# A change to a kernel

A Trainium2 kernel in raw Bass. Each change is traced through the code before it is run; then its result is given, and at the end why.

## The inputs

The reference program's inputs, by name, type and shape:

~~~text
L0_attn_x: float32 [16, 512, 128]
L0_attn_Wq: float32 [128, 128]
L0_attn_Wk: float32 [32, 128]
L0_attn_Wv: float32 [32, 128]
L0_attn_Wo: float32 [128, 128]
L0_attn_q_gain: float32 [16]
L0_attn_pair_mix: float32 [8, 2, 2]
L0_ffn_router_w: float32 [8, 128]
L0_ffn_w_gate: float32 [8, 256, 128]
L0_ffn_w_up: float32 [8, 256, 128]
L0_ffn_w_down: float32 [8, 128, 256]
~~~

## The kernel

This version passes the check below. Parts that the changes do not touch are left out, as marked.

~~~python
from contextlib import ExitStack
import concourse.bass as bass
import numpy as np
from concourse import mybir
F32 = mybir.dt.float32
F32R = mybir.dt.float32r
BF16 = mybir.dt.bfloat16
I32 = mybir.dt.int32
U32 = mybir.dt.uint32
ALU = mybir.AluOpType
ACT = mybir.ActivationFunctionType
AX = mybir.AxisListType
P = 128
SEQS, SEQ = 16, 512
DIM, HEADS, KV, HD = 128, 16, 4, 8
J = HEADS // KV
WIN = 32
CH = P // WIN
TPS = SEQ // P
NT = SEQS * TPS
TOK = SEQS * SEQ
QF, KF = HEADS * HD, KV * HD
RF = QF + KF
PF = 2 * RF + KF
EXP, FF = 8, 256
CAP = TOK + P
SLACK = EXP * (P - 1) // P
NB = 2 * NT + SLACK + 1
JITTER = 2.0 * 0.01
RT_OPS = 17
SPARE = 8
ROWS = EXP * CAP + SPARE * P
CELLS = SEQS * EXP
U = 8
RMS_EPS, LN_EPS = 1e-6, 1e-5
# ... lines 36 to 42 stand in the diff
class At:
    def __init__(self, i, c):
        self.i, self.c = i, c
    def live(self, n):
        return not isinstance(self.i, int) or 0 <= U * self.i + self.c < n
    @property
    def n(self):
        return self.i * U + self.c
    def mod(self, m):
        return self.c % m
    def per(self, m):
        return self.i * (U // m) + self.c // m
def wait(eng, sem, value):
    if not isinstance(value, int) or value > 0:
        eng.wait_ge(sem, value)
def apart(eng, passed):
    eng.sem_inc(passed, 1)
def run(eng, chain, per, q, at=0):
    count = [at]
    def link(ins):
        count[0] += 1
        ins.then_inc(chain, 1)
        eng.wait_ge(chain, q * per + count[0])
    return link
def steps(eng, total, pro, end, body):
    for s in range(pro):
        body(lambda lag, s=s: At(s // U, s % U - lag))
    with eng.Fori(pro // U, end // U) as i:
        for u in range(U):
            body(lambda lag, u=u: At(i, u - lag))
    for s in range(end, total):
        body(lambda lag, s=s: At(s // U, s % U - lag))
def kernel_body(nc, x, w_proj, rope, gain, wo_self, wo_pair, mix_self, mix_pair, w_router,
# ... lines 76 to 79 left out
    v_dram = nc.dram_tensor("v_rows", (TOK, KF), F32, kind="Internal").ap()
    x_v = x.rearrange("(t p) d -> p t d", p=P)
    out_v = out.rearrange("(t p) d -> p t d", p=P)
    with ExitStack() as ctx:
        def sb(name, shape, dt=F32):
            return ctx.enter_context(nc.sbuf_tensor(name, shape, dt))
        def sem(name):
            return ctx.enter_context(nc.semaphore(name))
        wp = sb("wp", [P, PF])
# ... lines 89 to 92 left out
        wor, wo = sb("wor", [P, DIM]), sb("wo", [P, DIM])
        wr = sb("wr", [P, EXP])
# ... lines 95 to 108 stand in the diff
        ln1, rs1, nb1 = sb("ln1", [P, 2, TPS]), sb("rs1", [P, 2, TPS]), sb("nb1", [P, 2, TPS])
        st2, mv2 = sb("st2", [P, TPS, 6]), sb("mv2", [P, 2, TPS, 2])
        ln2, rs2, nb2 = sb("ln2", [P, 2, TPS]), sb("rs2", [P, 2, TPS]), sb("nb2", [P, 2, TPS])
        xh, xhT = sb("xh", [P, 4, DIM]), sb("xhT", [P, 4, P])
        sq, ss = sb("sq", [P, 4, RF]), sb("ss", [P, 4, RF // HD])
        lnr, rr = sb("lnr", [P, 4, RF // HD]), sb("rr", [P, 4, RF // HD])
# ... lines 115 to 122 stand in the diff
        y, yT = sb("y", [P, 2, QF]), sb("yT", [P, 2, P])
        xn2, xn2T = sb("xn2", [P, 8, DIM]), sb("xn2T", [P, TPS, P])
        lg, dd = sb("lg", [P, TPS, EXP]), sb("dd", [P, 2, TPS, EXP])
        ab, ff = sb("ab", [P, TPS, EXP]), sb("ff", [P, 2, TPS, EXP])
        m12, ee = sb("m12", [P, 2, TPS]), sb("ee", [P, 2, TPS, EXP])
        iw, mi = sb("iw", [P, TPS, EXP]), sb("mi", [P, TPS])
        oh, ms = sb("oh", [P, 2, 2, TPS, EXP]), sb("ms", [P, TPS, EXP])
        keep, sums = sb("keep", [P, 2, TPS, EXP]), sb("sums", [P, 2, TPS])
        both = sb("both", [P, 2, TPS, EXP], BF16)
# ... lines 132 to 141 left out
        past = sb("past", [P, SEQS, 2 * TPS, 2 * EXP])
# ... lines 143 to 149 stand in the diff
        ga = sb("ga", [P, 8, 2, DIM])
        acc, oo = sb("acc", [P, 2, DIM]), sb("oo", [P, 4, DIM])
        chb = ctx.enter_context(nc.psum_tensor("chb", [P, CH, 512], F32))
        pp, pv, tp, pm = (ctx.enter_context(nc.psum_tensor(n, [P, 512], F32))
                          for n in ("pp", "pv", "tp", "pm"))
        tp16 = tp[0:2 * CH * KV, P:P + P // 2].bitcast(BF16)
        LG, PREF, TOT = P, P + TPS * EXP, P + 2 * TPS * EXP
        c_attn, c_moe, c_mem, c_tab, c_zero = (sem(n) for n in (
            "const_attn", "const_moe", "const_mem", "const_tab", "const_zero"))
        passed = sem("passed")
        x_in, v_saved, v_in = sem("x_in"), sem("v_saved"), sem("v_in")
        chain, rt_chain, rk_chain, tb_chain = (sem(n) for n in ("dve_chain", "rt_chain", "rk_chain", "tb_chain"))
        rec_ok, mh_ok, acc_ok = sem("rec_ok"), sem("mh_ok"), sem("acc_ok")
        ln1_stats, act_ln, rstd1, nb1_ok = sem("ln1_stats"), sem("act_ln"), sem("rstd1"), sem("nb1_ok")
        ln2_stats, rstd2, nb2_ok = sem("ln2_stats"), sem("rstd2"), sem("nb2_ok")
        xh_ok, tx_done, xhT_ok, proj_done = sem("xh_ok"), sem("tx_done"), sem("xhT_ok"), sem("proj_done")
        sq_ok, v_ok, t12_ok, ss_ok, rms_ok = (sem(n) for n in ("sq_ok", "v_ok", "t12_ok", "ss_ok", "rms_ok"))
        t3_ok, t4_ok, tr_ok, kprev_ok = sem("t3_ok"), sem("t4_ok"), sem("tr_ok"), sem("kprev_ok")
        kbd_ok, kbdr_ok, qr_ok, smax_done = sem("kbd_ok"), sem("kbdr_ok"), sem("qr_ok"), sem("smax_done")
        max_ok, mm_ok, tm_done, stm_ok = sem("max_ok"), sem("mm_ok"), sem("tm_done"), sem("stm_ok")
        st_done, exp_ok, pv_done, nd_ok, y_ok = (sem(n) for n in ("st_done", "exp_ok", "pv_done", "nd_ok", "y_ok"))
        ty_done, yT_ok, wo_done, x2_ok = sem("ty_done"), sem("yT_ok"), sem("wo_done"), sem("x2_ok")
        xn2_ok, tx2_done, xn2T_ok, lg_done = sem("xn2_ok"), sem("tx2_done"), sem("xn2T_ok"), sem("lg_done")
        lg_read, dd_ok, ee_ok, both_ok = sem("lg_read"), sem("dd_ok"), sem("ee_ok"), sem("both_ok")
        rank_done, rank_read, slot_ok = sem("rank_done"), sem("rank_read"), sem("slot_ok")
        scat = [sem(f"scattered{n}") for n in range(2)]
        cols_ok, colsT_done, tabs_ok, tail_ok, tail_in = (sem(n) for n in (
            "cols_ok", "colsT_done", "tabs_ok", "tail_ok", "tail_in"))
# ... lines 178 to 180 left out
        ht_done, hT_ok, dn_done, yb_ok = sem("ht_done"), sem("hT_ok"), sem("dn_done"), sem("yb_ok")
# ... lines 182 to 188 stand in the diff
        def _(sp):
# ... lines 190 to 226 left out
            sp.wait_ge(tail_in, EXP * 16)
            sp.wait_ge(c_zero, SPARE * 16)
            for n in range(2):
# ... lines 230 to 236 stand in the diff
                sp.dma_start(xb[:, b.mod(4), :], xs_dram[bass.ds(at, P), :])\
# ... lines 238 to 242 left out
            def slot(at, only=None):
                b = at(B_LOAD)
                if b.live(NB):
                    load(b)
                b = at(B_STORE)
                if b.live(NB):
                    store(b)
# ... lines 250 to 254 left out
            def turn(i, first=None, second=None):
                for u in range(U):
                    slot(lambda lag, u=u: At(i, u - lag))
                    if u == 2 and second is not None:
                        store_out(second * TPS + 2, 1)
                    if u == 6 and first is not None:
                        store_out(first * TPS, 0)
# ... lines 262 to 277 left out
        def _(act):
# ... lines 279 to 289 left out
            def step(at):
# ... lines 291 to 296 left out
                if t.live(NT):
                    r = t.mod(4)
                    act.wait_ge(ss_ok, t.n + 1)
                    nc.scalar.activation(lnr[:, r, :], ss[:, r, :], ACT.Ln, bias=HD * RMS_EPS).then_inc(act_ln, 1)
# ... lines 301 to 307 stand in the diff
                    if r > 0:
                        nc.scalar.copy(qk[0:WIN, r, RF:RF + KF], qk[P - WIN:P, r - 1, QF:RF])
                    for c in range(CH - 1):
# ... lines 311 to 320 stand in the diff
                    act.wait_ge(proj_done, t.n + 1)
                    wait(act, ss_ok, t.n - 3)
                    nc.scalar.activation(sq[:, t.mod(4), :], pp[:, 0:RF], ACT.Square).then_inc(sq_ok, 1)
# ... lines 324 to 327 left out
                if t.live(NT):
                    v, par = t.mod(4), t.mod(8) // 4
                    act.wait_ge(nb1_ok, t.per(4) + 1)
# ... lines 331 to 345 stand in the diff
                    if t.live(NT) and t.mod(4) == u:
                        par, q = t.mod(8) // 4, t.per(4)
                        act.wait_ge(stats, 2 * (q + 1))
                        nc.scalar.activation(ln[:, par, :], mv[:, par, :, 1], ACT.Ln, bias=LN_EPS).then_inc(done, 1)
                        act.wait_ge(done, 2 * q + 1)
                        nc.scalar.activation(rs[:, par, :], ln[:, par, :], ACT.Exp, scale=-0.5).then_inc(done, 1)
# ... lines 352 to 371 stand in the diff
                    act.wait_ge(nb2_ok, t.per(4) + 1)
                    wait(act, scat[par], t.per(8) * 2 * TPS * 16)
                    for v in range(TPS):
# ... lines 375 to 380 stand in the diff
                    wait(act, lg_done, t.per(4))
                    nc.scalar.copy(xn2T[:, :, :], tp[:, :].rearrange("p (v n) -> p v n", v=TPS)).then_inc(xn2T_ok, 1)
            act.wait_ge(c_mem, 1)
            steps(act, NT + L_SCAT + 1, PRO, NT, step)
            def slot(at):
                b = at(B_BT)
                if b.live(NB):
                    act.wait_ge(bt_done, b.n + 1)
                    wait(act, gu_done, b.n - 3)
                    nc.scalar.copy(xbT[:, b.mod(4), :], bt_ps[b.mod(2)][:, 0:P]).then_inc(xbT_ok, 1)
                b = at(B_HT)
                if b.live(NB):
                    act.wait_ge(ht_done, b.n + 1)
                    wait(act, dn_done, b.n - 3)
                    nc.scalar.copy(hT[:, b.mod(4), :], chb[:, 2 + b.mod(2), 0:FF]).then_inc(hT_ok, 1)
                b = at(B_GU)
                if b.live(NB):
                    act.wait_ge(gu_done, b.n + 1)
                    wait(act, h_ok, b.n - 1)
                    nc.scalar.activation(sil[:, b.mod(2), :], chb[:, b.mod(2), 0:FF], ACT.Silu).then_inc(sil_ok, 1)
# ... lines 401 to 403 left out
        def _(pe):
# ... lines 405 to 436 stand in the diff
                    m = both[:, t.mod(8) // 4, :, :]
# ... lines 438 to 444 left out
                    for v in range(TPS):
# ... lines 446 to 513 stand in the diff
                        for half in range(2):
                            for c in range(CH):
# ... lines 516 to 524 left out
                                last = nc.tensor.matmul(pv[c * WIN:(c + 1) * WIN, what * P:(what + 1) * P], lhs,
                                                        pT[:, t.mod(2), c, half * P:(half + 1) * P],
                                                        start=(half == 0), stop=(half == 1 or first),
                                                        tile_position=(0, c * WIN))
                    last.then_inc(pv_done, 1)
                t = at(L_TX2)
                if t.live(NT) and t.mod(4) == 3:
                    par = t.mod(8) // 4
                    pe.wait_ge(xn2_ok, t.per(4) + 1)
# ... lines 534 to 542 stand in the diff
                    pe.wait_ge(xn2T_ok, t.per(4) + 1)
                    if b.live(NT):
                        pe.wait_ge(x2_ok, b.n + 1)
                    for v in range(TPS):
# ... lines 547 to 552 stand in the diff
                last = nc.tensor.transpose(pm[0:1, n * P:(n + 1) * P], cols[:, n:n + 1], ident[:, :])
# ... lines 554 to 562 stand in the diff
                    pe.wait_ge(xbT_ok, b.n + 1)
                    wait(pe, h_ok, b.n - 1)
                    nc.tensor.matmul(chb[:, b.mod(2), :], xbT[:, b.mod(4), :], wgu[:, e, :],
                                     start=True, stop=True).then_inc(gu_done, 1)
                b = at(B_HT)
                if b.live(NB):
                    pe.wait_ge(h_ok, b.n + 1)
                    wait(pe, hT_ok, b.n - 1)
                    for k in range(2):
                        last = nc.tensor.transpose(chb[:, 2 + b.mod(2), k * P:(k + 1) * P],
                                                   h[:, b.mod(4), k * P:(k + 1) * P], ident[:, :])
                    last.then_inc(ht_done, 1)
                b = at(B_BT)
                if b.live(NB):
                    pe.wait_ge(xb_in[b.mod(4)], (b.per(4) + 1) * 16)
                    wait(pe, xbT_ok, b.n - 1)
                    nc.tensor.transpose(bt_ps[b.mod(2)][:, 0:P], xb[:, b.mod(4), :], ident[:, :]).then_inc(bt_done, 1)
                b = at(B_DN)
                if b.live(NB):
                    e = expert(b)
                    pe.wait_ge(hT_ok, b.n + 1)
                    wait(pe, yb_ok, b.n - 1)
                    for k in range(2):
# ... lines 586 to 592 stand in the diff
            nc.vector.memset(zero[:, :], 0.0).then_inc(chain, 1)
# ... lines 594 to 604 left out
            def stats(st, mv, t0, par, done, q):
                for v in range(TPS):
                    last = nc.vector.bn_stats(st[:, v, :], xa[:, t0 + v, :])
                last.then_inc(done, 1)
                dve.wait_ge(done, 2 * q + 1)
                apart(dve, passed)
                for v in range(TPS):
                    last = nc.vector.bn_aggr(mv[:, par, v, :], st[:, v, :])
                last.then_inc(done, 1)
# ... lines 614 to 620 stand in the diff
# ... lines 621 to 624 left out
                link(nc.vector.tensor_tensor(oh[:, par, k, :, :], iw[:, :, :], over_experts(mi[:, :]), ALU.is_equal))
# ... lines 626 to 634 stand in the diff
                link(nc.vector.tensor_reduce(m12[:, 0, :], lg[:, :, :], AX.X, ALU.max))
# ... lines 636 to 640 left out
                wait(dve, ee_ok, q)
                nc.vector.tensor_tensor(dd[:, 1, :, :], ms[:, :, :], over_experts(m12[:, 1, :]), ALU.subtract)\
# ... lines 643 to 648 stand in the diff
                                                    in1=dd[:, :, :, :], op0=ALU.mult, op1=ALU.add))
            def weigh(t):
                q, par = t.per(4), t.mod(8) // 4
                link = run(dve, rt_chain, RT_OPS, q, RT_OPS - 3)
                dve.wait_ge(ee_ok, q + 1)
                link(nc.vector.scalar_tensor_tensor(out=keep[:, :, :, :], in0=ff[:, :, :, :], scalar=0.0,
# ... lines 655 to 663 stand in the diff
                dve.wait_ge(rank_done, q + 1)
# ... lines 665 to 673 left out
# ... lines 674 to 679 stand in the diff
# ... lines 680 to 685 left out
                    nc.vector.tensor_tensor(y[:, t.mod(2), :].rearrange("p (h d) -> p h d", d=HD),
                                            nd[:, 0:P].rearrange("p (h d) -> p h d", d=HD),
                                            rec[:, :].unsqueeze(2).to_broadcast([P, HEADS, HD]), ALU.mult)\
                      .then_inc(y_ok, 1)
# ... lines 690 to 733 stand in the diff
# ... lines 734 to 746 left out
                for lag, u, mv, rs, nb, ready, done in ((1, 0, mv1, rs1, nb1, rstd1, nb1_ok),
                                                        (L_NB2, 3, mv2, rs2, nb2, rstd2, nb2_ok)):
                    t = at(lag)
                    if t.live(NT) and t.mod(4) == u:
                        par = t.mod(8) // 4
# ... lines 752 to 768 stand in the diff
# ... lines 769 to 803 left out
            link(nc.vector.scalar_tensor_tensor(out=low[0][:, EXP:CELLS], in0=nblk[:, 0:CELLS - EXP], scalar=0.0,
# ... lines 805 to 811 stand in the diff
            nc.vector.scalar_tensor_tensor(out=shifts_v[:, :, 0], in0=least[:, :], scalar=float(P), in1=first_slot,
# ... lines 813 to 820 left out
            def slot(at):
                b = at(B_GU)
                if b.live(NB):
                    dve.wait_ge(sil_ok, b.n + 1)
                    wait(dve, ht_done, b.n - 3)
                    nc.vector.tensor_tensor(h[:, b.mod(4), :], sil[:, b.mod(2), :], chb[:, b.mod(2), FF:2 * FF],
                                            ALU.mult).then_inc(h_ok, 1)
                b = at(B_DN)
                if b.live(NB):
                    dve.wait_ge(dn_done, b.n + 1)
                    wait(dve, yb_out[b.mod(4)], b.per(4) * 16)
                    nc.vector.tensor_copy(yb[:, b.mod(4), :], dn_ps[b.mod(2)][:, 0:DIM]).then_inc(yb_ok, 1)
# ... lines 833 to 842 left out
            def turn(i, m=None, half=0):
                for u in range(U):
                    slot(lambda lag, u=u: At(i, u - lag))
                    if m is not None and u % 2:
                        combine(m, half * TPS + u // 2)
# ... lines 848 to 865 left out
        def _(pool):
            def step(at):
# ... lines 868 to 879 stand in the diff
                    pool.wait_ge(t12_ok, t.n + 1)
                    nc.gpsimd.tensor_tensor(t3[:, r, :], t1[:, r, :], t2[:, r, :], ALU.add).then_inc(t3_ok, 1)
# ... lines 882 to 932 left out
    wq, wk, wv, wo = (a["L0_attn_" + n] for n in ("Wq", "Wk", "Wv", "Wo"))
# ... lines 934 to 946 left out
def _constants():
# ... lines 948 to 953 left out
    rope = np.stack([np.concatenate([np.tile(m, (1, HEADS)), np.tile(m, (1, KV)) * HD ** 0.5], 1)
# ... lines 955 to 960 stand in the diff
    smq[:WIN] = np.tile(np.eye(WIN), (1, J))
    smk[:WIN] = np.concatenate([np.tile(cur, (1, KV)), np.tile(old, (1, KV))], 1)
    stsel = np.zeros((P, CH, KV, WIN))
# ... lines 964 to 968 left out
    stmask[:WIN] = np.stack([np.tile(cur.T, (1, J)), np.tile(old.T, (1, J))], 1)
    cell_e = np.tile(np.arange(EXP), SEQS)
# ... lines 971 to 981 stand in the diff
        "stmask_in": stmask.astype(bfloat16),
# ... lines 983 to 1001 left out
~~~

## The check

Each version is built for the chip and then run in the instruction-level simulator with its race detector on. The run must end, and the outputs must be finite and agree with the reference within bounds. A version can fail by a data race, a semaphore race, a deadlock, NaN or inf, wrong values, a read of memory that it has not written, or a refusal by the build. The simulator fills memory that was never written with NaN and refuses most reads of bytes that still belong to an earlier tile.

## Change 1, to the kernel above

~~~diff
--- before.py
+++ after.py
@@ -36,7 +36,7 @@
 NEG = -1.7e38
 assert NB % U == 0 and KF == WIN and QF == P
 (L_XHAT, L_PROJ, L_RMS, L_TR, L_KBD, L_SMAX, L_ST, L_PV, L_OUT) = (2, 3, 4, 5, 6, 7, 8, 9, 10)
-(L_LN2, L_NB2, L_XN2, L_TX2, L_RT, L_RANK, L_SCAT) = (10, 11, 12, 13, 14, 15, 19)
+(L_WO, L_NB2, L_XN2, L_TX2, L_RT, L_RANK, L_SCAT) = (11, 12, 13, 14, 15, 16, 20)
 PRO = 24
 (B_LOAD, B_BT, B_GU, B_HT, B_DN, B_STORE) = (0, 2, 3, 4, 5, 6)
 C_FIRST = 4
@@ -95,14 +95,14 @@
         wgu = sb("wgu", [P, EXP, 2 * FF])
         wdn = sb("wdn", [P, EXP, 2, DIM])
         ident, ident16 = sb("ident", [P, P]), sb("ident16", [P, P], BF16)
-        kvmask = sb("kvmask", [P, KV, WIN])
+        kvmask = sb("kvmask", [P, 2, KV, WIN])
         oneblk = sb("oneblk", [P, KF])
         smq, smk = sb("smq", [P, P], BF16), sb("smk", [P, 2 * P], BF16)
         stsel = sb("stsel", [P, CH, P], BF16)
         stmov = sb("stmov", [P, 2, 2, P], BF16)
         tri = sb("tri", [P, 2, P], BF16)
         region = sb("region", [P, EXP])
-        cells = sb("cells", [P, 2 * CELLS + 2 + EXP])
+        cells = sb("cells", [P, 2 * CELLS + 2 + EXP + NB])
         zero = sb("zero", [P, DIM])
         xa = sb("xa", [P, NT, DIM])
         st1, mv1 = sb("st1", [P, TPS, 6]), sb("mv1", [P, 2, TPS, 2])
@@ -115,8 +115,8 @@
         t1, t2, t3, t4 = (sb(f"t{n}", [P, 4, RF]) for n in range(1, 5))
         vtok, vext = sb("vtok", [P, 8, KF]), sb("vext", [P, 8, CH, KF])
         qk = sb("qk", [P, 4, QF + 2 * KF])
-        kbd = sb("kbd", [P, 4, 2, KV, WIN])
-        kbdr, qr = sb("kbdr", [P, 4, 2, KV, WIN], F32R), sb("qr", [P, 4, QF], F32R)
+        kbd = sb("kbd", [P, 4, 2, 2, KV, WIN])
+        kbdr, qr = sb("kbdr", [P, 4, 2, 2, KV, WIN], F32R), sb("qr", [P, 4, QF], F32R)
         mx, mm = sb("mx", [P, 2, CH * KV]), sb("mm", [P, 2, 2, CH * KV], BF16)
         pT = sb("pT", [P, 2, CH, 2 * P])
         nd, rec = sb("nd", [P, 2 * P]), sb("rec", [P, HEADS])
@@ -143,7 +143,9 @@
         row_all = sb("row_all", [P, NT, 2], U32)
         off, delta = sb("off", [P, CELLS + 1]), sb("delta", [P, CELLS])
         ind, cols = sb("ind", [P, 4, CELLS]), sb("cols", [P, 4])
-        tabs, tail = sb("tabs", [1, 4, P], I32), sb("tail", [1, EXP], I32)
+        tabs, tail = sb("tabs", [1, 2 * P], I32), sb("tail", [1, EXP], I32)
+        digits, packed = sb("digits", [1, NB // U, U]), sb("packed", [1, NB // U], I32)
+        summed = sb("summed", [1, NB // U])
         xb, xbT = sb("xb", [P, 4, DIM]), sb("xbT", [P, 4, P])
         sil, h, hT = sb("sil", [P, 2, FF]), sb("h", [P, 4, FF]), sb("hT", [P, 4, FF])
         yb = sb("yb", [P, 4, DIM])
@@ -182,7 +184,6 @@
         limits_ok, row_chain, comb_ok = sem("limits_ok"), sem("row_chain"), sem("comb_ok")
         gath = [sem(f"gathered{n}") for n in range(2 * TPS)]
         stored = [sem(f"stored{n}") for n in range(2)]
-        tabs_flat = tabs[:, :, :].rearrange("a b c -> a (b c)")
         bt_ps, dn_ps = (tp, pm), (pp, pv)
         block = ctx.enter_context(nc.Block())
         @block.sync
@@ -230,7 +231,7 @@
                 sp.wait_ge(scat[n], NT * 16)
             sp.wait_ge(tabs_ok, 1)
             def addr(b):
-                return sp.value_load(tabs_flat[0:1, bass.ds(b, 1)], min_val=0, max_val=ROWS - P)
+                return sp.value_load(tabs[0:1, bass.ds(b, 1)], min_val=0, max_val=ROWS - P)
             def load(b):
                 at = addr(b.n)
                 wait(sp, bt_done, b.n - 3)
@@ -301,7 +302,7 @@
                     act.wait_ge(act_ln, t.n + 1)
                     wait(act, t4_ok, t.n - 3)
                     nc.scalar.activation(rr[:, r, :], lnr[:, r, :], ACT.Exp, scale=-0.5).then_inc(rms_ok, 1)
-                t = at(L_TR)
+                t = at(L_KBD)
                 if t.live(NT):
                     r = t.mod(4)
                     act.wait_ge(tr_ok, t.n + 1)
@@ -311,10 +312,8 @@
                         last = nc.scalar.copy(qk[(c + 1) * WIN:(c + 2) * WIN, r, RF:RF + KF],
                                               qk[c * WIN:(c + 1) * WIN, r, QF:RF])
                     last.then_inc(kprev_ok, 1)
-                t = at(L_KBD)
-                if t.live(NT):
-                    act.wait_ge(tr_ok, t.n + 1)
-                    wait(act, smax_done, t.n - 3)
+                if t.live(NT):
+                    wait(act, smax_done, 2 * t.n - 6)
                     nc.scalar.copy(qr[:, t.mod(4), :], qk[:, t.mod(4), 0:QF]).then_inc(qr_ok, 1)
                 t = at(L_PROJ)
                 if t.live(NT):
@@ -331,15 +330,10 @@
                     wait(act, tx_done, t.n - 3)
                     nc.scalar.activation(xh[:, v, :], xa[:, t.n, :], ACT.Identity, scale=rs1[:, par, v:v + 1],
                                          bias=nb1[:, par, v:v + 1]).then_inc(xh_ok, 1)
-                t = at(L_OUT)
-                if t.live(NT):
-                    act.wait_ge(ty_done, t.n + 1)
-                    wait(act, wo_done, t.n - 1)
-                    nc.scalar.copy(yT[:, t.mod(2), :], tp[:, 2 * P:3 * P]).then_inc(yT_ok, 1)
-                t = at(L_RT)
-                if t.live(NT) and t.mod(4) == 3:
-                    act.wait_ge(dd_ok, t.per(4) + 1)
-                    nc.scalar.activation(ee[:, :, :, :], dd[:, :, :, :], ACT.Exp).then_inc(ee_ok, 1)
+                t = at(L_KBD)
+                if t.live(NT):
+                    act.wait_ge(kbd_ok, t.n + 1)
+                    nc.scalar.copy(kbdr[:, t.mod(4), :, :, :, :], kbd[:, t.mod(4), :, :, :, :]).then_inc(kbdr_ok, 1)
                 for lag, u, stats, mv, ln, rs, done in ((1, 0, ln1_stats, mv1, ln1, rs1, rstd1),
                                                         (L_NB2, 3, ln2_stats, mv2, ln2, rs2, rstd2)):
                     t = at(lag)
@@ -352,20 +346,27 @@
                 t = at(L_ST)
                 if t.live(NT):
                     r = t.mod(2)
-                    act.wait_ge(st_done, t.n + 1)
                     wait(act, pv_done, t.n - 1)
-                    if t.mod(4) == 0:
-                        nc.scalar.activation(pT[:, r, 0, 0:P], chb[:, 0, 0:P], ACT.Exp)
-                        nc.scalar.activation(pT[:, r, 1, :], chb[:, 1, 0:2 * P], ACT.Exp)
-                    else:
-                        nc.scalar.activation(pT[:, r, 0:2, :], chb[:, 0:2, 0:2 * P], ACT.Exp)
-                    nc.scalar.activation(pT[:, r, 2:4, :], chb[:, 2:4, 0:2 * P], ACT.Exp).then_inc(exp_ok, 1)
+                    for half in range(2):
+                        act.wait_ge(st_done, 2 * t.n + half + 1)
+                        if t.mod(4) == 0 and half == 0:
+                            nc.scalar.activation(pT[:, r, 0, 0:P], chb[:, 0, 0:P], ACT.Exp)
+                            last = nc.scalar.activation(pT[:, r, 1, :], chb[:, 1, 0:2 * P], ACT.Exp)
+                        else:
+                            two = slice(2 * half, 2 * half + 2)
+                            last = nc.scalar.activation(pT[:, r, two, :], chb[:, two, 0:2 * P], ACT.Exp)
+                        last.then_inc(exp_ok, 1)
                 t = at(L_SMAX)
                 if t.live(NT):
                     act.wait_ge(tm_done, t.n + 1)
-                    wait(act, st_done, t.n - 1)
+                    wait(act, st_done, 2 * t.n - 2)
                     nc.scalar.copy(stmov[0:2 * CH * KV, t.mod(2), :, :],
                                    tp16.unsqueeze(1).to_broadcast([2 * CH * KV, 2, P])).then_inc(stm_ok, 1)
+                t = at(L_OUT)
+                if t.live(NT):
+                    act.wait_ge(ty_done, t.n + 1)
+                    wait(act, wo_done, t.n - 1)
+                    nc.scalar.copy(yT[:, t.mod(2), :], tp[:, 2 * P:3 * P]).then_inc(yT_ok, 1)
                 t = at(L_XN2)
                 if t.live(NT) and t.mod(4) == 3:
                     par = t.mod(8) // 4
@@ -375,6 +376,10 @@
                         last = nc.scalar.activation(xn2[:, TPS * par + v, :], xa[:, t.n - 3 + v, :], ACT.Identity,
                                                     scale=rs2[:, par, v:v + 1], bias=nb2[:, par, v:v + 1])
                     last.then_inc(xn2_ok, 1)
+                t = at(L_RT)
+                if t.live(NT) and t.mod(4) == 3:
+                    act.wait_ge(dd_ok, t.per(4) + 1)
+                    nc.scalar.activation(ee[:, :, :, :], dd[:, :, :, :], ACT.Exp).then_inc(ee_ok, 1)
                 t = at(L_TX2)
                 if t.live(NT) and t.mod(4) == 3:
                     act.wait_ge(tx2_done, t.per(4) + 1)
@@ -405,32 +410,75 @@
             pe.wait_ge(c_attn, 20 * 16)
             pe.wait_ge(c_mem, 3)
             def step(at):
+                t = at(L_SMAX)
+                if t.live(NT):
+                    r = t.mod(4)
+                    pe.wait_ge(kbdr_ok, t.n + 1)
+                    pe.wait_ge(qr_ok, t.n + 1)
+                    for pair in range(2):
+                        wait(pe, exp_ok, 2 * t.n - 3 + pair)
+                        rows = slice(pair * 2 * WIN, (pair + 1) * 2 * WIN)
+                        both_chunks = [(c, P if r == 0 and c == 0 else 2 * P) for c in (2 * pair, 2 * pair + 1)]
+                        for c, w in both_chunks:
+                            nc.tensor.matmul(chb[:, c, 0:w], smq[:, :], smk[:, 0:w], start=True, stop=False)
+                        for c, w in both_chunks:
+                            k = kbdr[rows, r, c % 2, :, :, :].rearrange("p a b c -> p (a b c)")
+                            last = nc.tensor.matmul(chb[:, c, 0:w], qr[rows, r, :], k[:, 0:w],
+                                                    start=False, stop=True)
+                        last.then_inc(smax_done, 1)
                 t = at(L_PROJ)
                 if t.live(NT):
                     pe.wait_ge(xh_ok, t.n + 1)
+                    b = at(L_OUT + 1)
+                    if b.live(NT):
+                        pe.wait_ge(yT_ok, b.n + 1)
                     b = at(L_SMAX + 1)
                     if b.live(NT):
                         pe.wait_ge(stm_ok, b.n + 1)
                     nc.tensor.transpose(tp[:, 0:P], xh[:, t.mod(4), :], ident[:, :]).then_inc(tx_done, 1)
-                t = at(L_SMAX)
+                t = at(L_WO)
+                if t.live(NT):
+                    pe.wait_ge(yT_ok, t.n + 1)
+                    b = at(L_RANK + 1)
+                    if b.live(NT) and b.mod(4) == 3:
+                        pe.wait_ge(rank_read, b.per(4) + 1)
+                    b = at(L_RT)
+                    if b.live(NT) and b.mod(4) == 3:
+                        pe.wait_ge(lg_read, b.per(4) + 1)
+                    nc.tensor.matmul(pm[:, 0:DIM], yT[:, t.mod(2), :], wo[:, :], start=True, stop=True)\
+                      .then_inc(wo_done, 1)
+                t = at(L_PROJ)
+                if t.live(NT):
+                    pe.wait_ge(xhT_ok, t.n + 1)
+                    wait(pe, t12_ok, t.n)
+                    nc.tensor.matmul(pp[:, 0:PF], xhT[:, t.mod(4), :], wp[:, :], start=True, stop=True)\
+                      .then_inc(proj_done, 1)
+                t = at(L_ST)
                 if t.live(NT):
                     r = t.mod(4)
-                    pe.wait_ge(kbdr_ok, t.n + 1)
-                    pe.wait_ge(qr_ok, t.n + 1)
-                    wait(pe, exp_ok, t.n - 1)
-                    width = [P if r == 0 and c == 0 else 2 * P for c in range(CH)]
-                    for c in range(CH):
-                        nc.tensor.matmul(chb[:, c, 0:width[c]], smq[:, :], smk[:, 0:width[c]], start=True, stop=False)
-                    for c in range(CH):
-                        rows = slice(c * WIN, (c + 1) * WIN)
-                        k = kbdr[rows, r, :, :, :].rearrange("p a b c -> p (a b c)")
-                        last = nc.tensor.matmul(chb[:, c, 0:width[c]], qr[rows, r, :], k[:, 0:width[c]],
-                                                start=False, stop=True)
-                    last.then_inc(smax_done, 1)
+                    pe.wait_ge(stm_ok, t.n + 1)
+                    mov = stmov[:, t.mod(2), :, :].rearrange("p a b -> p (a b)")
+                    k = kbd[:, r, :, :, :, :].rearrange("p n a b c -> p n a (b c)")
+                    for pair in range(2):
+                        b = at(L_SMAX)
+                        if b.live(NT):
+                            pe.wait_ge(max_ok, 2 * b.n + pair + 1)
+                        else:
+                            wait(pe, exp_ok, 2 * t.n - 1 + pair)
+                        rows = slice(pair * 2 * WIN, (pair + 1) * 2 * WIN)
+                        both_chunks = [(c, 1 if r == 0 and c == 0 else 2) for c in (2 * pair, 2 * pair + 1)]
+                        for c, halves in both_chunks:
+                            nc.tensor.matmul(chb[:, c, 0:halves * P], stsel[:, c, :], mov[:, 0:halves * P],
+                                             start=True, stop=False)
+                        for c, halves in both_chunks:
+                            for half in range(halves):
+                                last = nc.tensor.matmul(chb[:, c, half * P:(half + 1) * P], k[rows, c % 2, half, :],
+                                                        qk[rows, r, 0:QF], start=False, stop=(half == halves - 1))
+                        last.then_inc(st_done, 1)
                 t = at(L_RANK)
                 if t.live(NT) and t.mod(4) == 3:
                     pe.wait_ge(both_ok, t.per(4) + 1)
-                    b = at(L_OUT + 1)
+                    b = at(L_WO)
                     if b.live(NT):
                         pe.wait_ge(x2_ok, b.n + 1)
                     pref = pm[:, PREF:PREF + TPS * EXP].rearrange("p (v e) -> p v e", v=TPS)
@@ -446,68 +494,22 @@
                         last = nc.tensor.matmul(pm[:, TOT:TOT + EXP], tri[:, 1, :], m[:, v, :], start=False,
                                                 stop=(v == TPS - 1), skip_group_check=True)
                     last.then_inc(rank_done, 1)
-                t = at(L_PROJ)
-                if t.live(NT):
-                    pe.wait_ge(xhT_ok, t.n + 1)
-                    wait(pe, t12_ok, t.n)
-                    nc.tensor.matmul(pp[:, 0:PF], xhT[:, t.mod(4), :], wp[:, :], start=True, stop=True)\
-                      .then_inc(proj_done, 1)
-                t = at(L_OUT)
-                if t.live(NT):
-                    pe.wait_ge(y_ok, t.n + 1)
+                t = at(L_SMAX)
+                if t.live(NT):
+                    pe.wait_ge(mm_ok, t.n + 1)
                     b = at(L_PROJ)
                     if b.live(NT):
                         pe.wait_ge(xhT_ok, b.n + 1)
                     else:
-                        b = at(L_SMAX + 1)
+                        b = at(L_OUT + 1)
                         if b.live(NT):
-                            pe.wait_ge(stm_ok, b.n + 1)
-                    nc.tensor.transpose(tp[:, 2 * P:3 * P], y[:, t.mod(2), :], ident[:, :]).then_inc(ty_done, 1)
-                t = at(L_ST)
-                if t.live(NT):
-                    r = t.mod(4)
-                    pe.wait_ge(stm_ok, t.n + 1)
-                    pe.wait_ge(kbd_ok, t.n + 1)
-                    b = at(L_SMAX)
-                    if b.live(NT):
-                        pe.wait_ge(max_ok, b.n + 1)
-                    mov = stmov[:, t.mod(2), :, :].rearrange("p a b -> p (a b)")
-                    k = kbd[:, r, :, :, :].rearrange("p a b c -> p a (b c)")
-                    for c in range(CH):
-                        w = P if r == 0 and c == 0 else 2 * P
-                        nc.tensor.matmul(chb[:, c, 0:w], stsel[:, c, :], mov[:, 0:w], start=True, stop=False)
-                    for half in range(2):
-                        for c in range(CH):
-                            if half == 1 and c == 0 and r == 0:
-                                continue
-                            rows = slice(c * WIN, (c + 1) * WIN)
-                            last = nc.tensor.matmul(chb[:, c, half * P:(half + 1) * P], k[rows, half, :],
-                                                    qk[rows, r, 0:QF], start=False,
-                                                    stop=(half == 1 or (c == 0 and r == 0)))
-                    last.then_inc(st_done, 1)
-                t = at(L_OUT)
-                if t.live(NT):
-                    pe.wait_ge(yT_ok, t.n + 1)
-                    b = at(L_RANK)
-                    if b.live(NT) and b.mod(4) == 3:
-                        pe.wait_ge(rank_read, b.per(4) + 1)
-                    b = at(L_RT)
-                    if b.live(NT) and b.mod(4) == 3:
-                        pe.wait_ge(lg_read, b.per(4) + 1)
-                    nc.tensor.matmul(pm[:, 0:DIM], yT[:, t.mod(2), :], wo[:, :], start=True, stop=True)\
-                      .then_inc(wo_done, 1)
-                t = at(L_SMAX)
-                if t.live(NT):
-                    pe.wait_ge(mm_ok, t.n + 1)
-                    b = at(L_OUT)
-                    if b.live(NT):
-                        pe.wait_ge(yT_ok, b.n + 1)
+                            pe.wait_ge(yT_ok, b.n + 1)
                     nc.tensor.transpose(tp16, mm[:, t.mod(2), :, :].rearrange("p a b -> p (a b)"), ident16[:, :])\
                       .then_inc(tm_done, 1)
                 t = at(L_PV)
                 if t.live(NT):
                     r = t.mod(8)
-                    pe.wait_ge(exp_ok, t.n + 1)
+                    pe.wait_ge(exp_ok, 2 * t.n + 2)
                     pe.wait_ge(v_in, (t.per(4) + 1) * KV * 16)
                     wait(pe, nd_ok, t.n)
                     for what in range(2):
@@ -534,9 +536,10 @@
                     b = at(L_SMAX)
                     if b.live(NT):
                         pe.wait_ge(stm_ok, b.n + 1)
-                    b = at(L_OUT)
+                    b = at(L_OUT + 1)
                     if b.live(NT):
                         pe.wait_ge(yT_ok, b.n + 1)
+                    b = at(L_WO)
                     for v in range(TPS):
                         last = nc.tensor.transpose(tp[:, v * P:(v + 1) * P], xn2[:, TPS * par + v, :], ident[:, :])
                     last.then_inc(tx2_done, 1)
@@ -547,6 +550,19 @@
                         last = nc.tensor.matmul(pm[:, LG + v * EXP:LG + (v + 1) * EXP], xn2T[:, v, :], wr[:, :],
                                                 start=True, stop=True)
                     last.then_inc(lg_done, 1)
+                t = at(L_OUT)
+                if t.live(NT):
+                    pe.wait_ge(y_ok, t.n + 1)
+                    b = at(L_SMAX)
+                    if b.live(NT):
+                        pe.wait_ge(stm_ok, b.n + 1)
+                    b = at(L_TX2)
+                    if b.live(NT) and b.mod(4) == 3:
+                        pe.wait_ge(xn2T_ok, b.per(4) + 1)
+                    b = at(L_OUT + 1)
+                    if b.live(NT):
+                        pe.wait_ge(yT_ok, b.n + 1)
+                    nc.tensor.transpose(tp[:, 2 * P:3 * P], y[:, t.mod(2), :], ident[:, :]).then_inc(ty_done, 1)
             steps(pe, NT + L_SCAT + 1, PRO, NT, step)
             pe.wait_ge(cols_ok, 1)
             for n in range(4):
@@ -554,9 +570,11 @@
             last.then_inc(colsT_done, 1)
             pe.wait_ge(tabs_ok, 1)
             pe.wait_ge(c_moe, 32)
-            def expert(b):
-                return pe.value_load(tabs_flat[0:1, bass.ds(b.n + 2 * P, 1)], min_val=0, max_val=EXP - 1)
-            def slot(at):
+            def experts(i):
+                return pe.value_load(packed[0:1, bass.ds(i, 1)], min_val=0, max_val=EXP ** U - 1)
+            def slot(at, words):
+                def expert(b):
+                    return words[b.c // U] // EXP ** b.mod(U) % EXP
                 b = at(B_GU)
                 if b.live(NB):
                     e = expert(b)
@@ -586,7 +604,13 @@
                         last = nc.tensor.matmul(dn_ps[b.mod(2)][:, 0:DIM], hT[:, b.mod(4), k * P:(k + 1) * P],
                                                 wdn[:, e, k, :], start=(k == 0), stop=(k == 1))
                     last.then_inc(dn_done, 1)
-            steps(pe, NB + B_STORE, U, NB, slot)
+            def turn(i, words, upto=U):
+                for u in range(upto):
+                    slot(lambda lag, u=u: At(i, u - lag), words)
+            turn(0, {0: experts(0)})
+            with pe.Fori(1, NB // U) as i:
+                turn(i, {-1: experts(i - 1), 0: experts(i)})
+            turn(NB // U, {-1: experts(NB // U - 1)}, B_STORE)
         @block.vector
         def _(dve):
             nc.vector.memset(qk[:, :, :], 0.0).then_inc(chain, 1)
@@ -614,7 +638,8 @@
             first_slot = cells[:, 0:CELLS]
             step_expert = cells[:, CELLS:2 * CELLS]
             block_no = cells[:, 2 * CELLS:2 * CELLS + 2]
-            order = cells[:, 2 * CELLS + 2:]
+            powers = cells[0:1, 2 * CELLS + 2 + EXP:]
+            order = cells[:, 2 * CELLS + 2:2 * CELLS + 2 + EXP]
             def over_experts(a):
                 return a.unsqueeze(2).to_broadcast([P, TPS, EXP])
             def one_hot(link, k, par):
@@ -626,9 +651,6 @@
             def choose(t):
                 q, par = t.per(4), t.mod(8) // 4
                 link = run(dve, rt_chain, RT_OPS, q)
-                dve.wait_ge(lg_done, q + 1)
-                nc.vector.tensor_copy(lg[:, :, :].rearrange("p v e -> p (v e)"), pm[:, LG:LG + TPS * EXP])\
-                  .then_inc(lg_read, 1)
                 dve.wait_ge(lg_read, q + 1)
                 link(nc.vector.scalar_tensor_tensor(out=ab[:, :, :], in0=lg[:, :, :], scalar=-1.0,
                                                     in1=lg[:, :, :], op0=ALU.mult, op1=ALU.max))
@@ -643,6 +665,9 @@
                   .then_inc(dd_ok, 1)
                 dve.wait_ge(dd_ok, q + 1)
                 one_hot(link, 1, par)
+                wait(dve, rank_done, q - 1)
+                nc.vector.tensor_tensor(both[:, par, :, :], oh[:, par, 0, :, :], oh[:, par, 1, :, :], ALU.add)\
+                  .then_inc(both_ok, 1)
                 for k in range(2):
                     link(nc.vector.tensor_tensor(ff[:, k, :, :], ab[:, :, :], over_experts(m12[:, k, :]), ALU.max))
                 link(nc.vector.scalar_tensor_tensor(out=ff[:, :, :, :], in0=ff[:, :, :, :], scalar=JITTER,
@@ -655,9 +680,6 @@
                                                     in1=ee[:, :, :, :], op0=ALU.is_ge, op1=ALU.mult))
                 link(nc.vector.tensor_reduce(sums[:, :, :], keep[:, :, :, :], AX.X, ALU.add))
                 link(nc.vector.reciprocal(w12[:, bass.ds(t.n - 3, TPS), :].rearrange("p v k -> p k v"), sums[:, :, :]))
-                wait(dve, rank_done, q - 1)
-                nc.vector.tensor_tensor(both[:, par, :, :], oh[:, par, 0, :, :], oh[:, par, 1, :, :], ALU.add)\
-                  .then_inc(both_ok, 1)
             def slots(t):
                 q, par = t.per(4), t.mod(8) // 4
                 link = run(dve, rk_chain, 3, q)
@@ -674,6 +696,42 @@
                 wait(dve, scat[par], t.per(8) * 2 * TPS * 16)
                 nc.vector.tensor_copy(slot_r[:, par, :, :], slotf[:, :, :]).then_inc(slot_ok, 1)
             def step(at):
+                t = at(L_RT)
+                if t.live(NT) and t.mod(4) == 3:
+                    dve.wait_ge(lg_done, t.per(4) + 1)
+                    wait(dve, rt_chain, t.per(4) * RT_OPS)
+                    nc.vector.tensor_copy(lg[:, :, :].rearrange("p v e -> p (v e)"), pm[:, LG:LG + TPS * EXP])\
+                      .then_inc(lg_read, 1)
+                t = at(L_SMAX)
+                if t.live(NT):
+                    r = t.mod(2)
+                    def chunk_max(c0, c1, halves):
+                        src = chb[:, c0:c1, 0:halves * P].rearrange("p c (h g k) -> p c g h k", h=halves, g=KV)
+                        dst = mx[:, r, c0 * KV:c1 * KV].rearrange("p (c g) -> p c g", g=KV)
+                        return nc.vector.tensor_reduce(dst, src, AX.XY, ALU.max)
+                    dve.wait_ge(smax_done, 2 * t.n + 1)
+                    if t.mod(4) == 0:
+                        chunk_max(0, 1, 1)
+                        chunk_max(1, 2, 2).then_inc(max_ok, 1)
+                    else:
+                        chunk_max(0, 2, 2).then_inc(max_ok, 1)
+                    dve.wait_ge(smax_done, 2 * t.n + 2)
+                    chunk_max(2, 4, 2).then_inc(max_ok, 1)
+                    dve.wait_ge(max_ok, 2 * t.n + 2)
+                    wait(dve, tm_done, t.n - 1)
+                    nc.vector.tensor_scalar(mm[:, r, 0, :], mx[:, r, :], -1.0, None, ALU.mult).then_inc(mh_ok, 1)
+                    dve.wait_ge(mh_ok, t.n + 1)
+                    nc.vector.scalar_tensor_tensor(out=mm[:, r, 1, :], in0=mx[:, r, :], scalar=-1.0,
+                                                   in1=mm[:, r, 0, :], op0=ALU.mult, op1=ALU.subtract)\
+                      .then_inc(mm_ok, 1)
+                t = at(L_WO)
+                if t.live(NT):
+                    dve.wait_ge(wo_done, t.n + 1)
+                    nc.vector.tensor_tensor(xa[:, t.n, :], xa[:, t.n, :], pm[:, 0:DIM], ALU.add).then_inc(x2_ok, 1)
+                    if t.mod(4) == 3:
+                        dve.wait_ge(x2_ok, t.n + 1)
+                        apart(dve, passed)
+                        stats(st2, mv2, t.n - 3, t.mod(8) // 4, ln2_stats, t.per(4))
                 t = at(L_OUT)
                 if t.live(NT):
                     dve.wait_ge(pv_done, t.n + 1)
@@ -690,44 +748,16 @@
                 t = at(L_RT)
                 if t.live(NT) and t.mod(4) == 3:
                     choose(t)
-                t = at(L_SMAX)
-                if t.live(NT):
-                    r = t.mod(2)
-                    dve.wait_ge(smax_done, t.n + 1)
-                    def chunk_max(c0, c1, halves):
-                        src = chb[:, c0:c1, 0:halves * P].rearrange("p c (h g k) -> p c g h k", h=halves, g=KV)
-                        dst = mx[:, r, c0 * KV:c1 * KV].rearrange("p (c g) -> p c g", g=KV)
-                        return nc.vector.tensor_reduce(dst, src, AX.XY, ALU.max)
-                    if t.mod(4) == 0:
-                        chunk_max(0, 1, 1)
-                        chunk_max(1, 2, 2)
-                    else:
-                        chunk_max(0, 2, 2)
-                    chunk_max(2, 4, 2).then_inc(max_ok, 1)
-                    dve.wait_ge(max_ok, t.n + 1)
-                    wait(dve, tm_done, t.n - 1)
-                    nc.vector.tensor_scalar(mm[:, r, 0, :], mx[:, r, :], -1.0, None, ALU.mult).then_inc(mh_ok, 1)
-                    dve.wait_ge(mh_ok, t.n + 1)
-                    nc.vector.scalar_tensor_tensor(out=mm[:, r, 1, :], in0=mx[:, r, :], scalar=-1.0,
-                                                   in1=mm[:, r, 0, :], op0=ALU.mult, op1=ALU.subtract)\
-                      .then_inc(mm_ok, 1)
                 t = at(L_RANK)
                 if t.live(NT) and t.mod(4) == 3:
+                    weigh(t)
                     slots(t)
                 t = at(L_TR)
                 if t.live(NT):
                     dve.wait_ge(t4_ok, t.n + 1)
-                    wait(dve, st_done, t.n - 3)
+                    wait(dve, st_done, 2 * t.n - 6)
                     wait(dve, kprev_ok, t.n - 2)
                     nc.vector.transpose(qk[:, t.mod(4), 0:RF], t4[:, t.mod(4), :]).then_inc(tr_ok, 1)
-                t = at(L_KBD)
-                if t.live(NT):
-                    dve.wait_ge(kprev_ok, t.n + 1)
-                    nc.vector.tensor_tensor(
-                        kbd[:, t.mod(4), :, :, :],
-                        qk[:, t.mod(4), QF:QF + 2 * KF].rearrange("p (h k) -> p h k", h=2).unsqueeze(2)
-                        .to_broadcast([P, 2, KV, WIN]),
-                        kvmask[:, :, :].unsqueeze(1).to_broadcast([P, 2, KV, WIN]), ALU.mult).then_inc(kbd_ok, 1)
                 t = at(L_PROJ)
                 if t.live(NT):
                     r = t.mod(4)
@@ -752,17 +782,6 @@
                         dve.wait_ge(ready, 2 * (t.per(4) + 1))
                         nc.vector.scalar_tensor_tensor(out=nb[:, par, :], in0=mv[:, par, :, 0], scalar=-1.0,
                                                        in1=rs[:, par, :], op0=ALU.mult, op1=ALU.mult).then_inc(done, 1)
-                t = at(L_OUT)
-                if t.live(NT):
-                    dve.wait_ge(wo_done, t.n + 1)
-                    nc.vector.tensor_tensor(xa[:, t.n, :], xa[:, t.n, :], pm[:, 0:DIM], ALU.add).then_inc(x2_ok, 1)
-                    if t.mod(4) == 3:
-                        dve.wait_ge(x2_ok, t.n + 1)
-                        apart(dve, passed)
-                        stats(st2, mv2, t.n - 3, t.mod(8) // 4, ln2_stats, t.per(4))
-                t = at(L_RT)
-                if t.live(NT) and t.mod(4) == 3:
-                    weigh(t)
             steps(dve, NT + L_SCAT + 1, PRO, NT, step)
             link = run(dve, tb_chain, 0, 0)
             nc.vector.tensor_copy(tail[0:1, :], base[0:1, SEQS, :]).then_inc(tail_ok, 1)
@@ -805,7 +824,11 @@
                                                 in1=cnt[:, 0:CELLS - EXP], op0=ALU.is_gt, op1=ALU.mult))
             least = running(low[0], (low[1], low[0]), EXP, ALU.min)
             dve.wait_ge(colsT_done, 1)
-            nc.vector.tensor_copy(tabs_flat[0:1, :], pm[0:1, :]).then_inc(tabs_ok, 1)
+            nc.vector.tensor_copy(tabs[0:1, :], pm[0:1, 0:2 * P])
+            link(nc.vector.tensor_tensor(digits[0:1, :, :].rearrange("p i u -> p (i u)"), pm[0:1, 2 * P:2 * P + NB],
+                                         powers, ALU.mult))
+            link(nc.vector.tensor_reduce(summed[0:1, :], digits[0:1, :, :], AX.X, ALU.add))
+            nc.vector.tensor_copy(packed[0:1, :], summed[0:1, :]).then_inc(tabs_ok, 1)
             limits_v, shifts_v = (a[:, :, :].rearrange("p g (e n) -> p (g e) n", n=2) for a in (limits, shifts))
             nc.vector.tensor_copy(limits_v[:, :, 0], first_slot)
             nc.vector.tensor_copy(limits_v[:, :, 1], start[:, :])
@@ -868,12 +891,14 @@
                 t = at(L_KBD)
                 if t.live(NT):
                     pool.wait_ge(kprev_ok, t.n + 1)
-                    wait(pool, smax_done, t.n - 3)
-                    nc.gpsimd.tensor_tensor(
-                        kbdr[:, t.mod(4), :, :, :],
-                        qk[:, t.mod(4), QF:QF + 2 * KF].rearrange("p (h k) -> p h k", h=2).unsqueeze(2)
-                        .to_broadcast([P, 2, KV, WIN]),
-                        kvmask[:, :, :].unsqueeze(1).to_broadcast([P, 2, KV, WIN]), ALU.mult).then_inc(kbdr_ok, 1)
+                    wait(pool, st_done, 2 * t.n - 6)
+                    for par in range(2):
+                        last = nc.gpsimd.tensor_tensor(
+                            kbd[:, t.mod(4), par, :, :, :],
+                            qk[:, t.mod(4), QF:QF + 2 * KF].rearrange("p (h k) -> p h k", h=2).unsqueeze(2)
+                            .to_broadcast([P, 2, KV, WIN]),
+                            kvmask[:, par, :, :].unsqueeze(1).to_broadcast([P, 2, KV, WIN]), ALU.mult)
+                    last.then_inc(kbd_ok, 1)
                 t = at(L_RMS)
                 if t.live(NT):
                     r = t.mod(4)
@@ -955,6 +980,8 @@
                      for m in (cos, sin)], 1).astype(f)
     own = np.arange(KF) // HD
     kv = (own[:, None] == np.arange(KV)[None, :]).astype(f)
+    parity = np.arange(P)[:, None] // WIN % 2 == np.arange(2)[None, :]
+    spread = parity[:, :, None] * np.tile(kv, (CH, 1))[:, None, :]
     q, k = np.arange(WIN)[:, None], np.arange(WIN)[None, :]
     cur, old = np.where(k <= q, 0, NEG), np.where(k > q, 0, NEG)
     smq, smk = np.zeros((P, P)), np.zeros((P, 2 * P))
@@ -971,11 +998,12 @@
     step_e = np.append(cell_e[1:] - cell_e[:-1], 0)
     cells = np.concatenate([np.broadcast_to(cell_e * CAP, (P, CELLS)), np.broadcast_to(step_e, (P, CELLS)),
                             np.arange(P)[:, None], P + np.arange(P)[:, None],
-                            np.broadcast_to(EXP - np.arange(EXP), (P, EXP))], 1)
+                            np.broadcast_to(EXP - np.arange(EXP), (P, EXP)),
+                            np.broadcast_to(float(EXP) ** (np.arange(NB) % U), (P, NB))], 1)
     return {
         "rope": rope.reshape(TPS, P, 2, RF).transpose(1, 0, 2, 3),
         "ident_in": np.eye(P, dtype=f), "ident16_in": np.eye(P).astype(bfloat16),
-        "kvmask_in": np.broadcast_to(np.tile(kv, (CH, 1))[:, :, None], (P, KV, WIN)).astype(f),
+        "kvmask_in": np.broadcast_to(spread[:, :, :, None], (P, 2, KV, WIN)).astype(f),
         "oneblk_in": np.repeat(np.repeat(np.eye(KV), WIN, 0), HD, 1).astype(f),
         "smq_in": smq.astype(bfloat16), "smk_in": smk.astype(bfloat16),
         "stsel_in": stsel.reshape(P, CH, P).astype(bfloat16),
~~~

### Trace

1. Hunks in order.
 - Lags: L_OUT stays 10; L_LN2 goes; L_WO=11; RT 14, RANK 15→16, SCAT 19→20.
 - kvmask and kbd/kbdr gain a parity axis; cells gains NB columns; tabs becomes [1,2P]; digits, packed and summed are new.
 - SP addr reads tabs.
 - ACT: kprev copy moves to L_KBD; kbdr is now an ACT copy of kbd; exp runs in two halves; yT copy and ee move.
 - PE: order rebuilt, smax and st split by pair, WO one step after OUT, experts unpacked from a word.
 - DVE: lg copy first, both_ok early, weigh at L_RANK, kbd product gone.
 - Pool: writes kbd.
 - Constants: spread, powers.

2. Geometry of the scores. Pair 0 has rows 0:64, chunks 0 and 1; pair 1 has rows 64:128. Does contracting 64 rows mix two chunks? kbdr[rows, r, c%2] is masked by parity = (p//32)%2 == par, so chunk 1 (par 1) keeps rows 32:64 and rows 0:32 are zero. spread has shape [P,2,KV]: parity[:, :, None] is [128,2,1], tile(kv,(4,1)) is [128,KV], [:,None,:] gives [128,1,4]. Broadcast with trailing WIN gives [P,2,KV,WIN]. Correct. Zero times qr must be finite: the qr rows 0:32 hold the other chunk's q, finite. The start partition is 0 or 64, height 64, legal. k[:,0:w] with w=P takes half 0 (current). Flattening "p a b c" after integer indexing gives a=2 halves, 256 columns. Good.

3. First kprev copies: r==0 leaves qk[0:32, RF..] from the memset or stale; chunk 0 of r=0 uses halves=1, yet chunk 1 with pair rows 0:64 uses rows 0:32 of half 1, masked by zero. Those rows hold the zero memset at qk start ("nc.vector.memset(qk[:, :, :], 0.0)"), finite. For r=0 nothing ever writes that region, so it stays zero.

4. ACT order at L_KBD: tr_ok(t), copies, kprev_ok, then qr copy. Then later in the same step it waits kbd_ok(t) from Pool, which waits kprev_ok(t), earlier in ACT order. Pool's other waits there: st_done 2t−6, i.e. tile t−4 both pairs done; st for t−4 happens at step s with t=s−6, st tile s−8=t−2; t−4 is two steps back. Good. kbdr's overwriting: readers smax(t−4); ACT waited smax_done 2t−6 in the qr block just above. Good. kbd reader: st(t−4) and ACT copy of t−4. Is Pool ordered behind the ACT read of kbd(t−4)? st(t−4) came after smax(t−4), which waited kbdr_ok. Good.

5. kprev copy at L_KBD. It writes qk[.., RF:RF+KF] slot r; readers of slot r from tile t−4: Pool's kbd product for t−4, finished before kbd_ok(t−4). ACT waited kbd_ok(t−4). The cross-tile read is qk[P−WIN:P, r−1, QF:RF] of t−1, rewritten by DVE transpose of t+3, with "wait(dve, kprev_ok, t.n - 2)" for tile T=t+3: kprev_ok ≥ t+1, so tile t's copies done. Good. But also DVE transpose at T overwrites qk[:,r,0:RF], including QF:RF read by Pool kbd (T−4) and 0:QF read by st(T−4): st_done 2T−6 covers T−4 and follows kbd_ok. Does kprev wait deadlock? At step s DVE L_TR T=s−5 needs kprev of T−3=s−8, which ACT did at step s−2. Good.

6. st waits. The st of tile t no longer waits kbd_ok directly; smax(t) waited kbdr_ok, which follows kbd_ok. Good. chb banks: PE step order is smax(s−7), st(s−8). smax(a) pair waits exp_ok 2a−3+pair? Tile a−1 exps: total count 2(a−1)+pair+1 = 2a−1+pair. But the previous tenant of chb at smax(a), a=s−7, is st of tile s−9=a−2 in the preceding step, so count 2(a−2)+pair+1 = 2a−3+pair. Matches. Then st(t) of t=a−1 waits max_ok 2a+pair+1, the DVE reading smax(a). In the else arm (a ≥ NT): exp_ok 2t−1+pair = st(t−1) read. Good. Does max_ok at mod(4)==0 follow both reduces? DVE is FIFO and max_ok rides on the second; the first reduce touches bank 0, and PE st writes bank 0 after max_ok. Completion is in program order on that engine; the previous version used the same carrier, with a third reduce.

7. Exp: pair 0 for r=0: bank 0 width P, bank 1 2P; "last" on the second; the following smax pair 0 relies on the FIFO. pv waits exp_ok 2t+2. pT WAR: "wait(act, pv_done, t.n - 1)" is tile t−2. Good.

8. ACT step versus PE step cycles. ACT at L_ST waits st_done for tile s−8, PE: needs stm_ok(s−8) earlier ACT step, max_ok(s−7) from DVE, needing smax, needing kbdr(s−7) from step s−1. DVE max waits mm: tm_done(t−2). PE before reaching st: L_PROJ transpose (xh_ok: ACT tile s−3, earlier or same step? xh is L_XHAT=2, so step s−1), yT_ok of b=s−11: ACT step s−1 yT copy, needing ty_done(s−11) from PE end of step s−1. Good. WO t=s−11: yT_ok likewise. x2_ok at WO: the pm read. pm WO columns 0:128 of t overwrite: the previous WO tile's x2 read by DVE; is there a wait? PE L_RANK waits x2_ok of L_WO only on tiles mod 4==3, as does L_TX2. For other tiles, WO(t) waits yT_ok(t): ACT yT copy follows ty_done(t), PE transpose after y_ok(t). DVE in step: SMAX, WO (x2 of t−1 at step s−1), then OUT (y of t at step s−1). y_ok(t) follows x2(t−1) on DVE in order. So ordered.

9. WO waits rank_read of b=at(L_RANK+1) : tile s−17, PE rank ran at step s−1; DVE slots at step s−1. lg_read of L_RT tile s−14: TX2 at step s−1 wrote lg; DVE lg copy sits first in step s. Its wait: lg_done(step s−1, PE) and rt_chain q*17, previous group's weigh, done at L_RANK, step +2, i.e. earlier than the next RT at +4. Good. SMAX on DVE follows it; no cycle. Logits' matmul banks pm while DVE reads pm: TX2 waits x2_ok of L_WO (b reassigned), then later DVE reads of pm: lg copy vs PE pm writes WO waits lg_read. RANK at step s (t=s−16) coincides mod 4 with s−16≡3; RT s−14: differing phase. RANK waits x2_ok of s−11. Good; rank_read's WO is next step. TX2 at s−13: phase s≡0; RANK s≡3; the WO at that step waited rank_read. Good.

10. tp bank. Users per step: tx(s−3), tm(s−7), tx2(s−13), ty(s−10). tx waits yT_ok(s−11) and stm_ok(s−8): the last step's ty and tm. tx2 last step: ty waited xn2T_ok. tm waits xhT_ok(s−3). xhT reader is left out, but was already so awaited. tx2 waits stm_ok(s−7), ty waits stm_ok and xn2T_ok and yT(s−11). ACT order: stm at L_SMAX, yT(s−10) after it, xn2 for L_XN2, ee, xn2T copy at L_TX2. But yT_ok(s−10): ACT waits ty_done(s−10) before the xn2T copy of the same step; PE's ty(s−10) comes after "pe.wait_ge(xn2T_ok, b.per(4) + 1)" in the same step, and that needs the ACT xn2T copy, later in ACT's order than the yT wait. Is L_OUT in ACT seen in the same step's numbering? ACT "t = at(L_OUT)" uses the same lag 10 as PE's "t = at(L_OUT)", with ty_done t.n+1.

11. Hand run at s=16: TX2 t=3, OUT t=6. PE: transposes tx2, then waits xn2T_ok ≥ 1 inside TX2 itself. ACT at step 16: L_SMAX t=9 copy, then L_OUT t=6 waits ty_done ≥ 7. ty for tile 6 is PE's last item in step 16. ACT cannot reach "act.wait_ge(tx2_done, ...)" until ty_done 7. PE stands at xn2T_ok ≥ 1, ty not issued. Does anything else raise xn2T_ok? Only the copy behind L_TX2 on ACT. Could ACT be reaching TX2 in an earlier step? Its body is per step with t=at(L_TX2), t=3 only at s=16. Is the printed L_OUT block before L_TX2 in ACT? Yes: SMAX, OUT, XN2, RT, TX2. So PE waits for ACT and ACT for PE.

12. The lag in ACT's OUT is exactly 10 with no +1, and PE's final block uses t=at(L_OUT) too; ty(6) has no other issue point. The cycle stands, in the prologue (PRO=24 steps, live tiles). PE also waits xn2T_ok before logits, a printed context line, so removing the ty wait would not alter it.

13. Remaining: packed words ≤ 8^8−1 = 16777215, below 2^24, so exact in fp32. words[b.c // U]: c=u−lag ≥ −6 gives −1 or 0. Fine.

14. Forecast: the ACT/PE cycle at the first group (s=16) holds on every schedule, before any output, so a hang is expected.

Verdict before the run: it deadlocks (chance of passing: 4 in 100).

### Result

The version deadlocked.

~~~text
DeadlockException: Deadlock detected!
simulate(): machine quiescent with 8 timeline(s) still parked — deadlock:
  Core 0: ACT waits for PE, PE waits for ACT.
  The program has branches, so an instruction said to be still to come may never run.
  Core 0: ACT is stuck at I-1648 (EventSemaphore, just before kernel.py:369): ty_done (Sem149) is 7 and must be >= 8. PE I-3528 (Matmult, kernel.py:565) would add 1, but comes 7 instructions after I-3519, where PE is stuck; 24 more instructions would add to it.
  Core 0: PE is stuck at I-3519 (EventSemaphore, just before kernel.py:550): xn2T_ok (Sem155) is 0 and must be >= 1. ACT I-1651 (TensorCopy, kernel.py:387) would add 1, but comes 2 instructions after I-1648, where ACT is stuck; 7 more instructions would add to it.
  Core 0: SP is stuck at I-168 (EventSemaphore, just before kernel.py:197): v_ok (Sem128) is 15 and must be >= 16. ACT I-1669 (TensorCopy, kernel.py:325) would add 1, but comes 14 instructions after I-1648, where ACT is stuck; 16 more instructions would add to it.
  Core 0: DVE is stuck at I-6272 (TensorCopy, kernel.py:703): lg_done (Sem156) is 0 and must be >= 1. PE I-3523 (Matmult, kernel.py:550) would add 1, but comes 4 instructions after I-3519, where PE is stuck; 7 more instructions would add to it.
  Core 0: PL is stuck at I-8881 (EventSemaphore, just before kernel.py:896): kprev_ok (Sem135) is 12 and must be >= 13. ACT I-1663 (TensorCopy, kernel.py:312) would add 1, but comes 10 instructions after I-1648, where ACT is stuck; 19 more inst
~~~

## Trying a fix

Steps 10 to 12 found this cycle, with one slip: the tuple makes `L_TX2` 14, so it closes at step 17. There ACT's `ty_done` 7 of 8 is tile 7, and PE's `xn2T_ok` 0 of 1 is tile 3. ACT must copy `xn2T` before waiting for `ty_done`.

~~~diff
--- before.py
+++ after.py
@@ -363,9 +363,4 @@
                     nc.scalar.copy(stmov[0:2 * CH * KV, t.mod(2), :, :],
                                    tp16.unsqueeze(1).to_broadcast([2 * CH * KV, 2, P])).then_inc(stm_ok, 1)
-                t = at(L_OUT)
-                if t.live(NT):
-                    act.wait_ge(ty_done, t.n + 1)
-                    wait(act, wo_done, t.n - 1)
-                    nc.scalar.copy(yT[:, t.mod(2), :], tp[:, 2 * P:3 * P]).then_inc(yT_ok, 1)
                 t = at(L_XN2)
                 if t.live(NT) and t.mod(4) == 3:
@@ -386,4 +381,9 @@
                     wait(act, lg_done, t.per(4))
                     nc.scalar.copy(xn2T[:, :, :], tp[:, :].rearrange("p (v n) -> p v n", v=TPS)).then_inc(xn2T_ok, 1)
+                t = at(L_OUT)
+                if t.live(NT):
+                    act.wait_ge(ty_done, t.n + 1)
+                    wait(act, wo_done, t.n - 1)
+                    nc.scalar.copy(yT[:, t.mod(2), :], tp[:, 2 * P:3 * P]).then_inc(yT_ok, 1)
             act.wait_ge(c_mem, 1)
             steps(act, NT + L_SCAT + 1, PRO, NT, step)
~~~

ACT now drains `tp` in the order in which PE fills it: `stm`, `xn2T`, `yT`. The later `yT` copy is first awaited in PE's next step, and the waits now ahead of it, on `scat`, `dd_ok` and `tx2_done`, need no `yT_ok` of the same step. Counts and space are unchanged. The remaining risk is code that the hang kept from running, such as the tail steps and the packed expert words, so a pass is likely but not certain. Chance of passing: 86 in 100.

The patched version passed the check.

The run confirms the reordered ACT step and the code that the hang hid; the patched version was not run on a chip. The patch cures the fault. It gives up issuing the `yT` copy ahead of L_XN2, L_RT and L_TX2. "ACT must copy": issuing `ty` ahead of L_TX2 on PE would also do, if its wait for that step's `xn2T_ok` were dropped and the `tx2` transposes waited for the `yT_ok` of the same step's L_OUT tile. The waits now ahead of the `yT` copy also include `nb2_ok`, which DVE raises one step earlier, and an `lg_done` that belongs to the previous group of four tiles. The forecast's word on `scat` and `dd_ok` rests partly on left-out Pool and DVE lines.

## Why change 1 failed

The deciding rule comes from the code: each engine meets its waits in the order written. Before the change both engines took L_OUT ahead of L_TX2: PE issued `ty` before the `tx2` transposes, and ACT copied `yT` before `xn2T`. The change moved only PE's side behind. A chip would hang too; the Trainium skill's page on debugging hangs lists unsatisfiable semaphore waits as a cause.

The trace in hindsight. Step 11 decided it, finding the right cycle and the PE wait that the message reports.

False steps:
- Step 1, "RT 14": the diff sets L_RT to 15.
- Step 9, "L_RT tile s−14", "TX2 at s−13" and weigh at "step +2": tiles s−15 and s−14, and one step later. TX2 therefore falls at s≡1, not "s≡0", and "the WO at that step waited rank_read" is false: that wait belongs to the WO one step earlier, at s≡0. PE still passes it before TX2, and TX2, RT and RANK stay one lag apart, so the step's ordering holds.
- Step 10, "tx2(s−13)": s−14.
- Step 11, "s=16: TX2 t=3, OUT t=6" and "ty_done ≥ 7": step 17, tile 7, at least 8; the L_SMAX tile there is 10, not 9. "t=3 only at s=16" is s=17.
- Step 12, "ty(6)": ty(7).
- Step 14, "s=16": s=17.

To carry over. When blocks are reordered in per-engine software-pipelined steps, evaluate the new lags, then compare each pair of blocks that two engines share. If the two engines take them in opposite orders, and each stands at a wait that only an instruction behind the other's wait can satisfy, they park on each other.
